# A change to a kernel

A Trainium2 kernel in raw Bass. Each change is traced through the code before it is run; then its result is given, and at the end why.

## The inputs

From the reference program:

~~~python
kernel_name = 'mk_gnn_ffn_d1_gnn_r8_cf3b71'
~~~

The reference program's inputs, by name, type and shape:

~~~text
x: float32 [12500, 256]
src: int32 [212500]
dst: int32 [212500]
L0_gnn_W1: float32 [256, 256]
L0_gnn_b1: float32 [256]
L0_gnn_W2: float32 [256, 256]
L0_gnn_b2: float32 [256]
L0_gnn_gamma1: float32 [256]
L0_gnn_beta1: float32 [256]
L0_gnn_gamma2: float32 [256]
L0_gnn_beta2: float32 [256]
L0_ffn_router_w1: float32 [256, 128]
L0_ffn_router_b1: float32 [128]
L0_ffn_router_w2: float32 [128, 6]
L0_ffn_router_b2: float32 [6]
L0_ffn_expert_w1: float32 [6, 256, 256]
L0_ffn_expert_b1: float32 [6, 256]
L0_ffn_expert_w2: float32 [6, 256, 256]
L0_ffn_expert_b2: float32 [6, 256]
L0_ffn_expert_w3: float32 [6, 256, 256]
L0_ffn_expert_b3: float32 [6, 256]
~~~

## The kernel

This version passes the check below. Parts that the changes do not touch are left out, as marked.

~~~python
from contextlib import ExitStack
import numpy as np
import concourse.bass as bass
from concourse import mybir
F32 = mybir.dt.float32
BF16 = mybir.dt.bfloat16
I32 = mybir.dt.int32
U32 = mybir.dt.uint32
ALU = mybir.AluOpType
ACT = mybir.ActivationFunctionType
AX = mybir.AxisListType
RMAX = bass.bass_isa.ReduceOp.max
RADD = bass.bass_isa.ReduceOp.add
P = 128
RB = 112
BPC = 4
CH = RB * BPC
EC = P
CPG = 4
GE = EC * CPG
WIN = 64
GWIN = 256
# ... lines 23 to 25 left out
SLOTS = 8
BIG = float(1 << 20)
EPS = 1e-5
def sizes(n_nodes, n_edges):
    n_chunks = -(-n_nodes // CH)
# ... lines 31 to 36 left out
def wait(eng, sem, value):
    if not isinstance(value, int) or value > 0:
        eng.wait_ge(sem, value)
def hold(eng):
    eng.nop(nofuse=True)
class Chain:
    def __init__(self, eng, sem):
        self.eng, self.sem, self.base, self.n = eng, sem, 0, 0
# ... lines 45 to 50 left out
def gnn_moe(nc, N, E, x, src, dst, W1, b1, W2, b2, gamma1, beta1, gamma2, beta2,
            rw1, rb1, rw2, rb2, ew1, eb1, ew2, eb2, ew3, eb3, out):
    D = x.shape[1]
    KH = D // P
    NX = ew1.shape[0]
    NCH, NG, NT, STRIDE = sizes(N, E)
    STRIDES = NG // STRIDE
    NPAD = NCH * CH
    NBLK = NCH * BPC
    NW = -(-NPAD // GWIN)
    WIDTH = max(NPAD, NW * GWIN)
    WMAX = NPAD - WIN
# ... lines 63 to 69 stand in the diff
    DBASE = 4 if DSTEPS % 4 == 0 else 2
    HWIN = 12
    NBASE = DSTEPS // DBASE
    BASE_GROUPS = NG // NBASE
    LATE = 2 * min(4, NCH // 6, WIDTH // (2 * BPC * (D + 9)))
    EARLY = NCH - LATE
    ROW = D + 8
    XR = NPAD + TOK
    DUOS = [(a, b) for a in range(NX) for b in range(a + 1, NX)]
    NDUO = len(DUOS)
    TILES = (NPAD + NDUO * (TOK - 1)) // TOK
# ... lines 81 to 87 stand in the diff
    with ExitStack() as ctx:
        def sb(name, shape, dt=F32):
            return ctx.enter_context(nc.sbuf_tensor(name, shape, dt))
        def sem(name):
            return ctx.enter_context(nc.semaphore(name))
        def sems(name, n):
            return [sem(f"{name}{i}") for i in range(n)]
        acc = sb("acc", [P, KH, WIDTH])
        dinvT = sb("dinvT", [P, WIDTH])
# ... lines 97 to 104 stand in the diff
        wconv = sb("wconv", [P, 2, KH, D])
        vec = sb("vec", [P, 6, KH])
        ident = sb("ident", [P, P])
        iota_bf = sb("iota_bf", [P, GWIN], BF16)
        idx_stage = sb("idx_stage", [P, 2, SLOTS], I32)
        relk = sb("relk", [P, CPG])
        wrow = sb("wrow", [1, NT * P], I32)
        bnst = sb("bnst", [P, KH, NCH, 6])
        ln_part = sb("ln_part", [RB, 3, BPC])
        ln_mean = sb("ln_mean", [RB, NBLK])
        ln_rstd = sb("ln_rstd", [RB, NBLK])
        ln_tmp = sb("ln_tmp", [RB, 3, NBLK])
        dcol = sb("dcol", [RB, NBLK])
        dn = sb("dn", [NBLK, RB])
        wlo = sb("wlo", [P, NT])
        whi = sb("whi", [P, NT])
        w_int = sb("w_int", [P, NT], I32)
        flags = sb("flags", [P, 4])
        bad_int = sb("bad_int", [P, 1], I32)
        bn_mv = sb("bn_mv", [P, KH, 2])
        bn_sc = sb("bn_sc", [P, 4, KH])
        marker = sb("marker", [P, 2, 5])
        win_rows = sb("win_rows", [WIN, 2, D])
        ps = ctx.enter_context(nc.psum_tensor("ps", [P, 8, 512], F32))
# ... lines 129 to 135 left out
        iota_i = accflat[:, 5 * TE:5 * TE + GWIN].bitcast(I32)
        lent = [5 * TE + GWIN]
# ... lines 138 to 143 left out
        dstT_i, digit_i = lend(4 * TG * CPG).bitcast(I32), lend(4 * TG * CPG).bitcast(I32)
        loT, hiT = lend(2 * TG * CPG).bitcast(BF16), lend(2 * TG * CPG).bitcast(BF16)
        hrT = lend(2 * TG * CPG).bitcast(BF16)
# ... lines 147 to 153 left out
        oh_win = [oh_hi[u % 2][:, u // 2 * HWIN:(u // 2 + 1) * HWIN, :] for u in range(DBASE)]
        rel3 = relT.rearrange("p (g j) -> p g j", j=CPG)
        src3 = srcT.bitcast(I32).rearrange("p (g j) -> p g j", j=CPG)
# ... lines 157 to 178 stand in the diff
            def take(self, parts, *shape):
                n = int(np.prod(shape))
                a = self.mem[0:parts, self.at:self.at + n]
                self.at += n
                assert self.at <= self.mem.shape[1]
# ... lines 184 to 188 left out
        B2 = 2 * BPC
        EA, EB = 2 * KH * D + 2 * KH + 1, KH * D + D
        old_dinv = Region(dinvT)
        x_in = [[xbuf[0:RB, 0, :, :], xbuf[0:RB, 1, :, :]], [old_dinv.take(RB, BPC, D) for _ in range(2)]]
        xhat = [old_dinv.take(RB, BPC, D) for _ in range(2)]
        rhT = old_dinv.take(P, CH)
# ... lines 195 to 209 left out
        old_rows = Region(dinvT[:, 0:4 * BPC * D])
        reached = old_rows.take(1, NDUO, LEVELS)
        behind, jump = old_rows.take(1, TILES, NDUO), old_rows.take(1, TILES, NDUO)
        old_ring, old_tables = Region(ring), Region(tables)
        xrow = [mem.take(RB, B2, ROW) for mem in (old_ring, old_tables, old_dinv, old_dinv)]
# ... lines 215 to 239 left out
        def w_of(u, x, m, k, n0, n1):
            at = (0, KH * D, EA)[m] + k * D
            return we[u][x][:, at + n0:at + n1]
# ... lines 243 to 254 left out
        stat_x_in, stats_done = sems("stat_x_in", 2), sem("stats_done")
# ... lines 256 to 258 left out
        got = sems("got", SLOTS)
        stage_ready, chunks_used = sem("stage_ready"), sem("chunks_used")
        oh_fast, ev_fast = sem("oh_fast"), sem("ev_fast")
        win_kept, win_turned = sem("win_kept"), sem("win_turned")
        oh_gen, mm_gen, ev_gen, rk_gen = sems("oh_gen", 2), sems("mm_gen", 2), sems("ev_gen", 2), sems("rk_gen", 2)
# ... lines 264 to 270 stand in the diff
        relu_done, y_ready, y_kept, y_turned = sem("relu_done"), sem("y_ready"), sem("y_kept"), sem("y_turned")
        xhat_done, zb_done, z_turned, x1_done = sem("xhat_done"), sem("zb_done"), sem("z_turned"), sem("x1_done")
# ... lines 273 to 275 left out
        xf_done, z_added = sems("xf_done", 2), sem("z_added")
# ... lines 277 to 279 left out
        routed_out = sems("routed_out", XBUFS)
        ln_bias_ready = sem("ln_bias_ready")
        masks_made, ones_made, counted, fill_ready, filled = sem("masks_made"), sem("ones_made"), sem("counted"), sem("fill_ready"), sem("filled")
        tiles_known, rows_in = sem("tiles_known"), sems("rows_in", 2)
# ... lines 284 to 286 left out
        y_biased, y_weighted, ids_ready, added = sem("y_biased"), sem("y_weighted"), sem("ids_ready"), sems("added", 2)
        NCONST = 2 + 6
        NROUTER, NEXPERT = 4, 4 * NX + 2 * KH
        GATHERS = NG * CPG
        STAGES = GATHERS // SLOTS + 2
        L1, L2 = 0, 1
        def nodes(ap, t):
            return ap[bass.ds(t * CH, CH), :].rearrange("(b p) f -> p b f", p=RB)
        def in_pairs(eng, body, last=PAIRS):
            for u in range(2):
                body(u, u)
            if last > 1:
                with eng.Fori(1, last) as i:
                    for u in range(2):
                        body(i * 2 + u, u)
        def turned_rows(q):
            return ps[0:RB, 2 * q:2 * q + 2, :].rearrange("p a (b f) -> p (a b) f", b=2)
        def in_fours(eng, body, first=0, last=NCH):
            for t in range(first, 4):
                body(t, t % 4)
            if NCH > 8:
                with eng.Fori(1, NCH // 4 - 1) as i:
                    for q in range(4):
                        body(i * 4 + q, q)
            for t in range(max(NCH - 4, 4), last):
                body(t, t % 4)
        def strides(eng, fours, end, middle=None):
            per = STRIDE // 4
            def stride(g):
                at = 0
                if isinstance(g, int) and g == 0:
                    fours(0)
                    at = 1
                for upto, then in ((per // 2, middle), (per, end)):
                    if upto > at:
# ... lines 322 to 324 left out
                        at = upto
# ... lines 326 to 358 left out
        def _(sp):
# ... lines 360 to 372 left out
            def stat_load(t, u):
                wait(sp, stats_done, t - 1)
                sp.dma_start(xbuf[0:RB, u, :, :], nodes(x, t)).then_inc(stat_x_in[u], 16)
            def late_load(n):
                sp.dma_start(x_late[:, bass.ds(n * BPC, BPC), :], nodes(x, EARLY + n)).then_inc(late_in, 16)
            for u in range(2):
                stat_load(u, u)
            with sp.Fori(1, LATE + 1) as i:
# ... lines 381 to 383 left out
            if LATE + 1 < EARLY // 2:
                with sp.Fori(LATE + 1, EARLY // 2) as i:
# ... lines 386 to 388 left out
            sp.dma_start(dinv_dram.rearrange("(h l) -> h l", l=P), dg[:, :]).then_inc(dn_in, 16)
            sp.wait_ge(dn_in, 16)
# ... lines 391 to 408 stand in the diff
                sp.wait_ge(stored[q], 16 * (NCH // 4))
            dinv_row = dinv_dram.rearrange("(o n) -> o n", o=1)
            DINV_STEP = 2 * STRIDE * CPG // NCH
# ... lines 412 to 423 stand in the diff
                sp.dma_start(rw1_sb, rw1.rearrange("(k p) n -> p k n", p=P)).then_inc(router_in, 16)
                sp.dma_start(rb1_sb, rb1.rearrange("(p o) -> p o", o=1)).then_inc(router_in, 16)
                sp.dma_start(rw2_sb, rw2).then_inc(router_in, 16)
                sp.dma_start(rb2_sb, rb2.rearrange("(o n) -> o n", o=1).to_broadcast([RB, NX])).then_inc(router_in, 16)
            def x_load(t, q):
                wait(sp, x1_done, t - 3)
                sp.dma_start(x_in[q // 2][q % 2], nodes(x, t)).then_inc(x_in_sem[q], 16)
            for q in range(4):
                x_load(q, q)
            with sp.Fori(1, NCH // 4) as i:
# ... lines 434 to 436 left out
            for e in range(NX):
                for w, at in ((ew1, 0), (ew2, KH * D), (ew3, EA)):
                    sp.dma_start(wx[:, e, at:at + KH * D].rearrange("p (k n) -> p k n", k=KH),
                                 w[e, :, :].rearrange("(k p) n -> p k n", p=P)).then_inc(experts_in, 16)
                sp.dma_start(wx[:, e, EA + KH * D:EA + EB], eb3[e:e + 1, :].to_broadcast([P, D])).then_inc(experts_in, 16)
            with nc.allow_non_contiguous_dma(reason="small vectors, one feature a partition"):
                for b_d, at in ((eb1, 2 * KH * D), (eb2, 2 * KH * D + KH)):
                    for k in range(KH):
                        sp.dma_start(wx[:, :, at + k], b_d[:, k * P:(k + 1) * P].rearrange("e p -> p e")).then_inc(experts_in, 16)
            sp.wait_ge(tiles_known, 1)
            tails = [sp.value_load(tail_int[0:1, e:e + 1], min_val=e * XR, max_val=e * XR + NPAD) for e in range(NDUO)]
# ... lines 448 to 451 left out
            for tail in tails:
                sp.dma_start(routed[bass.ds(tail, TOK), :].rearrange(whole, b=TB), fill_flat).then_inc(filled, 16)
# ... lines 454 to 456 left out
            def tile_load(s, u):
                wait(sp, y_biased, 3 * s - 5 if not isinstance(s, int) or s >= 2 else 0)
                hold(sp)
                at = sp.value_load(tile_at_int[0:1, bass.ds(s, 1)], min_val=0, max_val=NDUO * XR)
                sp.dma_start(tile_rows[u].rearrange("p b f -> p (b f)"),
                             routed[bass.ds(at, TOK), :].rearrange(whole, b=TB)).then_inc(rows_in[u], 16)
# ... lines 463 to 467 left out
        def _(pool):
            pool.memset(ident[:, :], 0.0).then_inc(ident_ready, 1)
            pool.iota(iota_i, pattern=[[1, GWIN]], base=0, channel_multiplier=0).then_inc(iota_ready, 1)
# ... lines 471 to 479 left out
            def gathers(layer):
                done = layer * GATHERS
                for q in range(4):
                    pool.wait_ge(stored[q], 16 * (NCH // 4) * (layer + 1))
                def gather(i, u, first):
                    c0 = i * (2 * SLOTS) + u * SLOTS
                    pool.wait_ge(stage_ready, i * 2 + u + 1 + layer * STAGES)
                    for s in range(SLOTS):
                        wait(pool, chunks_used, c0 + s - SLOTS + 1 + done)
# ... lines 489 to 500 left out
            def keep_y(t, u):
                pool.wait_ge(y_ready, t + 1)
                hold(pool)
                pool.tensor_copy(acc[:, :, bass.ds(t * CH, CH)], ybuf[u]).then_inc(y_kept, 1)
# ... lines 505 to 532 left out
            def put_rows(s, u):
                pool.wait_ge(y_weighted, s + 1)
                wait(pool, added[1 - u], 16 * TB * (half(s - 1, 1 - u) + 1) if not isinstance(s, int) or s > 0 else 0)
                hold(pool)
                for b in range(TB):
                    pool.indirect_dma_start(
                        out=out, out_offset=bass.IndirectOffsetOnAxis(ap=out_idx[:, u, b:b + 1], axis=0),
# ... lines 540 to 544 left out
        def _(act):
            act.wait_ge(dst_turned, 1)
            for n in range(NT):
                ng = min(P, TG - n * P)
                turned = ps[:, NT + n, :].rearrange("p (j g) -> p g j", j=CPG)
                last = act.activation(src3[:, n * P:n * P + ng, :], turned[:, 0:ng, :], ACT.Copy)
# ... lines 551 to 553 left out
            def row_stats(t, u):
# ... lines 555 to 558 left out
                for b in range(BPC):
# ... lines 560 to 562 left out
                act.activation(ln_mean[:, bass.ds(t * BPC, BPC)], ln_part[:, 0, :], ACT.Copy, scale=1.0 / D)
                row_steps.step(act.activation(ln_part[:, 1, :], ln_part[:, 0, :], ACT.Copy, scale=-1.0 / D))
                hold(act)
                for b in range(BPC):
# ... lines 567 to 570 left out
                act.activation(ln_tmp[:, 0, bass.ds(t * BPC, BPC)], ln_part[:, 2, :], ACT.Copy, scale=1.0 / D).then_inc(stats_done, 1)
            in_pairs(act, row_stats, EARLY // 2)
            act.wait_ge(root_wanted, 1)
# ... lines 574 to 602 stand in the diff
                    wait(act, chunks_used, (i - 1) * (2 * SLOTS) + u * SLOTS + SLOTS + done)
                    hold(act)
                    act.activation(idx_stage[:, u, :], srcidx[:, bass.ds(i * (2 * SLOTS) + u * SLOTS, SLOTS)],
                                   ACT.Copy).then_inc(stage_ready, 1)
# ... lines 607 to 609 left out
                def keep_window(g, u):
                    act.wait_ge(chunks_used, (g + 1) * CPG + done)
                    wait(act, win_turned, g - 1 + layer * NG if not isinstance(g, int) or g > 1 else 0)
                    hold(act)
                    act.activation(win_rows[:, u, :], ps[0:WIN, u, 0:D], ACT.Copy).then_inc(win_kept, 1)
# ... lines 615 to 619 left out
                def add_bias(t):
                    act.wait_ge(lin_scaled[layer], t + 1)
                    hold(act)
                    for k in range(KH):
                        last = act.activation(acc[:, k, bass.ds(t * CH, CH)], lin_tmp[:, k, :], ACT.Identity,
                                              bias=vec[:, 3 * layer, k:k + 1])
                    last.then_inc(lin_biased[layer], 1)
                def stride_end(g):
                    if not isinstance(g, int) or g >= 3:
# ... lines 629 to 634 left out
                with act.Else():
                    stages(0)
                    with act.Fori(1, NG // 4 + 1) as i:
                        stages(i)
                    with act.Fori(0, NCH) as t:
# ... lines 640 to 647 left out
            act.wait_ge(bn_ready, 1)
            def relu(t):
                for k in range(KH):
# ... lines 651 to 673 stand in the diff
            act.wait_ge(ln_bias_ready, 1)
            def norm_x(t, u, par):
                act.wait_ge(x_in_sem[par * 2 + u], 16 * (NCH // 4 + t // 4 + 1))
                wait(act, x1_done, t - 1)
                hold(act)
                for b in range(BPC):
                    at = t * BPC + b
                    last = act.activation(xhat[u][:, b, :], x_in[par][u][:, b, :], ACT.Identity,
                                          bias=ln_bias[:, bass.ds(at, 1)], scale=ln_rstd[:, bass.ds(at, 1)])
                last.then_inc(xhat_done, 1)
            def norm_x1(p, q):
# ... lines 685 to 687 left out
                for b in range(BPC):
                    at = BPC + b
                    last = act.activation(rbuf[0:RB, 1, b, :], xrow[q][:, at, 0:D], ACT.Identity,
                                          bias=shift8[:, at:at + 1], scale=rstd8[:, at:at + 1])
                last.then_inc(xf_done[1], 1)
            def batch_norm2(t, u):
                wait(act, z_turned, t - 1)
                hold(act)
                for k in range(KH):
                    last = act.activation(zb[u][:, k, :], acc[:, k, bass.ds(t * CH, CH)], ACT.Identity,
                                          bias=bn_sc[:, 3, k:k + 1], scale=bn_sc[:, 2, k:k + 1])
                last.then_inc(zb_done, 1)
            def keep_xfT(t):
# ... lines 701 to 703 left out
                act.activation(xfT, ps[:, 4:4 + KH, 0:CH], ACT.Copy).then_inc(xfT_done, 1)
            def router_hidden(t):
# ... lines 706 to 708 left out
                act.activation(rhT, ps[:, 6, 0:CH], ACT.Relu, bias=rb1_sb[:, 0:1]).then_inc(rhT_done, 1)
# ... lines 710 to 745 left out
            def take_hidden(s, u, x, e):
# ... lines 747 to 752 left out
                act.activation(we[u][x][:, 0:EA].unsqueeze(1), wx[:, bass.ds(e, 1), 0:EA], ACT.Copy).then_inc(expert_a, 1)
            def take_last(s, u, x, e):
# ... lines 755 to 758 left out
                act.activation(we[u][x][:, EA:EA + EB].unsqueeze(1), wx[:, bass.ds(e, 1), EA:EA + EB], ACT.Copy).then_inc(expert_b, 1)
            def keep_xT(s):
# ... lines 761 to 763 left out
                act.activation(xT, ps[:, 0, :].rearrange("p (k n) -> p k n", k=KH), ACT.Copy).then_inc(xT_done, 1)
            def hidden(layer, s, u, x):
                done, used, hT, out_sem = ((l1_done, (l2_done, 4 * s + 2 * x - 2), h1T, h1_act),
                                           (l2_done, (l3_done, 2 * s + x - 1), h2T, h2_act))[layer]
                if not isinstance(s, int) or s > 0:
# ... lines 769 to 797 left out
        def _(dve):
            chain = Chain(dve, dve_chain)
# ... lines 800 to 805 stand in the diff
            dve.memset(marker[:, 0, 3:4], 0.0).then_inc(edges_ready, 1)
            step(dve.tensor_scalar(tmp_f, dst_f, 0.0, BIG, ALU.is_lt, ALU.mult))
# ... lines 808 to 811 left out
            step(dve.tensor_tensor(whi[:, :], whi[:, :], wlo[:, :], ALU.subtract))
            dve.wait_ge(group_ready, 1)
            step(dve.tensor_copy(group_f, group_i))
            step(dve.tensor_scalar(group_lo, group_f, CH / STRIDE, -float(CH), ALU.mult, ALU.add))
# ... lines 816 to 820 left out
            step(dve.tensor_scalar(flags[:, 2:3], flags[:, 1:2], float(WIN), None, ALU.is_lt))
# ... lines 822 to 825 left out
            def keep_table(table):
                for n in range(NT):
                    ng = min(P, TG - n * P)
                    turned = ps[:, n, :].rearrange("p (j g) -> p g j", j=CPG)
# ... lines 830 to 832 left out
            for n in range(NT):
                last = dve.tensor_scalar(dst_f[:, n, :], dst_f[:, n, :], wlo[:, n:n + 1], None, ALU.subtract)
            last.then_inc(rel_ready, 1)
            keep_table(dstT_i.rearrange("p (g j) -> p g j", j=CPG)).then_inc(dst_kept, 1)
# ... lines 837 to 852 left out
            dve.tensor_tensor(hrT[:, 0:NG * CPG].rearrange(by_base, b=NBASE), hiT[:, 0:NG * CPG].rearrange(by_base, b=NBASE),
                              base_f.unsqueeze(2).to_broadcast([P, NBASE, DBASE * DCH]), ALU.subtract).then_inc(base_ready, 1)
            dve.wait_ge(base_ready, 1)
            def deg_step(d, u, high, oh, before):
# ... lines 857 to 862 left out
                dve.tensor_tensor(oh, iota_rep[:, 0:width, :],
                                  high[:, here].unsqueeze(1).to_broadcast([P, width, DCH]), ALU.is_equal).then_inc(deg_onehot, 1)
# ... lines 865 to 903 left out
            step(mean_var(st_late, sum_late, dif_late, m2_late, ln_mean[:, NBLK - LATE_BLOCKS:NBLK],
# ... lines 905 to 913 left out
            def aggregate(run):
                def sums(at, width):
                    return acc[:, :, bass.ds(at, width)]
                def partial(u, width):
                    return ps[:, 2 * u:2 * u + KH, 0:width]
                def make_onehot(g, u):
                    for j in range(CPG):
                        last = dve.tensor_scalar(onehot[:, u, j, 0:WIN], iota_bf[:, 0:WIN],
                                                 relT[:, bass.ds(g * CPG + j, 1)], None, ALU.is_equal)
                    last.then_inc(oh_fast, 1)
                def fast(g, u):
                    dve.wait_ge(chunks_used, (g + 1) * CPG + run * GATHERS)
                    hold(dve)
                    make_onehot(g + 2, u)
                    w = dve.value_load(wrow[0:1, bass.ds(g, 1)], min_val=0, max_val=WMAX)
                    dve.wait_ge(win_turned, g + 1 + run * NG)
                    wait(dve, ev_fast, g + run * NG if not isinstance(g, int) or g > 0 else 0)
                    dve.tensor_tensor(sums(w, WIN), sums(w, WIN), ps[:, 2 + u, 0:KH * WIN].rearrange("p (k w) -> p k w", k=KH),
                                      ALU.add).then_inc(ev_fast, 1)
                def general(g):
                    dve.wait_ge(rk_gen[run], g * (NW + 1) + 1)
                    hold(dve)
                    dve.tensor_copy(relk[:, :], relT[:, bass.ds(g * CPG, CPG)]).then_inc(rk_gen[run], 1)
                    with dve.Fori(0, NW) as k:
                        s = g * NW + k
                        dve.wait_ge(rk_gen[run], g * (NW + 1) + k + 2)
# ... lines 940 to 946 stand in the diff
                        dve.wait_ge(mm_gen[run], s + 2)
                        dve.wait_ge(ev_gen[run], s + 1)
                        hold(dve)
                        dve.tensor_tensor(sums(k * GWIN, GWIN), sums(k * GWIN, GWIN), partial(0, GWIN),
                                          ALU.add).then_inc(ev_gen[run], 1)
                    dve.memset(marker[:, run, 2:3], 0.0).then_inc(chunks_used, CPG)
                def scale(t, bank=4):
# ... lines 954 to 957 left out
                    part = dinvT[:, bass.ds(t * CH, CH)].unsqueeze(1).to_broadcast([P, KH, CH])
                    dve.tensor_tensor(lin_tmp, ps[:, bank:bank + KH, 0:CH], part, ALU.mult).then_inc(lin_scaled[run], 1)
                def stats(t, width=CH):
                    dve.wait_ge(lin_biased[run], t + 1)
                    hold(dve)
                    for k in range(KH):
                        last = dve.bn_stats(bnst[:, k, bass.ds(t, 1), :].rearrange("p o s -> p (o s)"),
                                            acc[:, k, bass.ds(t * CH, width)])
# ... lines 966 to 969 left out
                def stride_end(g):
                    if not isinstance(g, int) or g >= 2:
                        scale(g - 2)
                    if not isinstance(g, int) or g >= 3:
# ... lines 974 to 984 left out
                with dve.Else():
# ... lines 986 to 988 left out
                    with dve.Fori(0, NG) as g:
# ... lines 990 to 993 left out
                    with dve.Fori(1, NCH) as t:
# ... lines 995 to 1005 left out
                dve.tensor_tensor(bn_sc[:, 3, :], vec[:, 3 * run + 2, :], bn_sc[:, 3, :], ALU.subtract).then_inc(bn_ready, 1)
            dve.wait_ge(dn_turned, 1)
            step(dve.tensor_copy(dcol[:, :], ps[0:RB, 7, 0:NBLK]))
# ... lines 1009 to 1038 stand in the diff
            def y_cols(t, u):
                dve.wait_ge(relu_done, t + 1)
                wait(dve, y_turned, t - 1)
# ... lines 1042 to 1063 stand in the diff
            dve.memset(ones_bf, 1.0).then_inc(ones_made, 1)
            dve.tensor_scalar(region_start, iota_bf[0:RB, 0:NDUO], float(XR), None, ALU.mult)
            dve.wait_ge(masks_made, 4)
# ... lines 1067 to 1069 left out
            step(dve.tensor_tensor(ln_bias, ln_mean[:, :], ln_rstd[:, :], ALU.mult))
# ... lines 1071 to 1074 left out
            def x1_rows(t, u, par, p, q):
                x1 = xrow[q][:, u * BPC:(u + 1) * BPC, 0:D]
# ... lines 1077 to 1088 left out
                for b in range(BPC):
                    last = dve.bn_stats(st8[:, u * BPC + b, :], x1[:, b, :])
# ... lines 1091 to 1120 left out
            def route1(i):
# ... lines 1122 to 1127 left out
                dve.tensor_tensor(lg, lg, over(lmax), ALU.subtract).then_inc(sh_done, 1)
# ... lines 1129 to 1133 left out
            def route2(i):
# ... lines 1135 to 1142 left out
                dve.tensor_tensor(gap, pmax2, pmax, ALU.subtract).then_inc(gap_done, 1)
                rstep(dve.tensor_tensor(duo, which1, which2, ALU.add))
                dve.tensor_tensor(mb_bf, across(duo_mark), duo.to_broadcast([RB, B2, NDUO]), ALU.is_equal).then_inc(mb_ready, 1)
# ... lines 1146 to 1285 left out
        def _(pe):
            def turn(out, in_, last_sem=None):
                n = in_.shape[0]
                return pe.transpose(out, in_, ident[0:n, 0:n])
# ... lines 1290 to 1311 left out
            with pe.Fori(0, NBASE) as b:
                base = pe.value_load(base_i[0:1, bass.ds(b, 1)], min_val=0, max_val=NHI - 1)
                for k in range(DBASE):
                    pe.wait_ge(deg_onehot, b * DBASE + k + 1)
                    hold(pe)
                    for j in range(DCH // 2):
                        last = pair_product(k, j, oh_win[k], bass.ds(base, HWIN), False, False)
# ... lines 1319 to 1329 left out
            with pe.If(uncounted == 1):
                for u in range(2):
                    deg_product(u, u, first=u == 0, final=False)
                if DSTEPS > 4:
                    with pe.Fori(1, DSTEPS // 2 - 1) as i:
# ... lines 1335 to 1347 left out
            bad = pe.value_load(bad_int[0:1, 0:1], min_val=0, max_val=1)
            def aggregate(run):
# ... lines 1350 to 1359 stand in the diff
                def turn_window(g, u):
                    pe.wait_ge(win_kept, g + 1 + run * NG)
                    wait(pe, ev_fast, g - 1 + run * NG if not isinstance(g, int) or g > 1 else 0)
                    hold(pe)
                    for k in range(KH):
                        last = turn(ps[:, 2 + u, k * WIN:(k + 1) * WIN], win_rows[:, u, k * P:(k + 1) * P])
                    last.then_inc(win_turned, 1)
                def fast(i, q):
                    g, u = i * 4 + q, q % 2
                    pe.wait_ge(oh_fast, g + 1 + run * (NG + 2))
# ... lines 1370 to 1379 stand in the diff
                    g = i * 2 + u
                    for j in range(CPG):
                        landed(u * CPG + j, i)
                    hold(pe)
                    with pe.Fori(0, NW) as k:
# ... lines 1385 to 1387 left out
                        for j in range(CPG):
                            last = product(j, u * CPG + j)
                        last.then_inc(mm_gen[run], 1)
                def lin_part(t, m, bank=4):
                    for k in range(KH):
                        last = pe.matmul(ps[:, bank + m, 0:CH], wconv[:, run, k, m * P:(m + 1) * P],
                                         acc[:, k, bass.ds(t * CH, CH)], start=k == 0, stop=k == KH - 1)
# ... lines 1395 to 1407 left out
                def stride_middle(g):
                    if not isinstance(g, int) or g >= 2:
                        pe.wait_ge(ev_fast, g * STRIDE + run * NG)
                        lin_begin(g - 2)
                def stride_end(g):
                    if not isinstance(g, int) or g >= 2:
# ... lines 1414 to 1423 left out
                with pe.Else():
                    with pe.Fori(0, NG // 2) as i:
# ... lines 1426 to 1429 left out
                    with pe.Fori(1, NCH) as t:
                        lin(t)
            pe.wait_ge(dn_in, 32)
            turn(ps[0:RB, 7, 0:NBLK], dn[:, :]).then_inc(dn_turned, 1)
            def v_turn(t, q):
                pe.wait_ge(v_ready, t + 1)
# ... lines 1436 to 1442 stand in the diff
            pe.wait_ge(v_kept, NCH)
# ... lines 1444 to 1457 stand in the diff
            def turn_z(t, u):
                pe.wait_ge(zb_done, t + 1)
                wait(pe, z_added, t - 1)
                hold(pe)
                for b in range(BPC):
                    for k in range(KH):
                        at = (b % 2) * D + k * P
                        last = turn(ps[0:RB, 2 * u + b // 2, at:at + P], zb[u][:, k, b * RB:(b + 1) * RB])
                last.then_inc(z_turned, 1)
            def router(t, u, q):
# ... lines 1468 to 1470 left out
                for b in range(BPC):
                    for k in range(KH):
                        last = turn(ps[:, 4 + k, b * RB:(b + 1) * RB], rbuf[0:RB, u, b, k * P:(k + 1) * P])
                last.then_inc(x_turned, 1)
            def router_mm(t):
# ... lines 1476 to 1478 left out
                for k in range(KH):
                    last = pe.matmul(ps[:, 6, 0:CH], rw1_sb[:, k, :], xfT[:, k, :], start=k == 0, stop=k == KH - 1)
                last.then_inc(rh_done, 1)
            def router_logits(t, u):
# ... lines 1483 to 1485 left out
                for b in range(BPC):
                    at = (u * BPC + b) * 8
                    last = pe.matmul(ps[0:RB, 7, at:at + NX], rhT[:, b * RB:(b + 1) * RB], rw2_sb, start=True, stop=True)
# ... lines 1489 to 1534 left out
            def hidden(layer, s, u, x):
                if layer == 0:
                    pe.wait_ge(xT_done, s + 1)
                    pe.wait_ge(expert_a, 2 * s + x + 1)
                    for f in (h2_act, h2_dve):
                        wait(pe, f, 2 * s + x - 1 if not isinstance(s, int) or s > 0 else 0)
# ... lines 1541 to 1603 left out
~~~

## The check

Each version is built for the chip and then run in the instruction-level simulator with its race detector on. The run must end, and the outputs must be finite and agree with the reference within bounds. A version can fail by a data race, a semaphore race, a deadlock, NaN or inf, wrong values, a read of memory that it has not written, or a refusal by the build. The simulator fills memory that was never written with NaN and refuses most reads of bytes that still belong to an earlier tile.

## Change 1, to the kernel above

~~~diff
--- before.py
+++ after.py
@@ -63,7 +63,6 @@
     TG = min(NT * P, NG + 32)
     TAIL = N - (NCH - 1) * CH
     PAIRS = NCH // 2
-    PARTS = 3
     LOW = P // 2
     NHI = NPAD // LOW
     DSTEPS = NG * CPG // DCH
@@ -81,7 +80,7 @@
     TILES += TILES % 2
     LEVELS = -(-NPAD // TOK)
     assert D == 256 and 3 <= STRIDES <= NCH + 1 and PAIRS >= 4 and NPAD % P == 0 and NHI <= GWIN and LATE < EARLY // 2 and NHI >= 2 * HWIN and NHI % 2 == 0 and NHI // 2 <= P and 2 * (NHI + HWIN) <= 512 and DSTEPS >= 4 and NBLK <= P and NT <= 4 and 0 < TAIL <= CH and rw1.shape[1] == P and TILES <= GWIN and NX <= 8 and KH * TOK <= 512 and TB * D <= 512
-    t_dram = [nc.dram_tensor(f"messages_{n}", (NPAD, PARTS * D), BF16, kind="Internal").ap() for n in (1, 2)]
+    t_dram = [nc.dram_tensor(f"messages_{n}", (NPAD, D), F32, kind="Internal").ap() for n in (1, 2)]
     routed = nc.dram_tensor("routed_rows", (NDUO * XR + TOK, ROW), F32, kind="Internal").ap()
     w_dram = nc.dram_tensor("window_starts", (NT * P,), I32, kind="Internal").ap()
     dinv_dram = nc.dram_tensor("dinv_row", (NPAD,), F32, kind="Internal").ap()
@@ -97,8 +96,8 @@
         tables = sb("tables", [P, 2 * max(TG * CPG, KH * 2 * CH)])
         relT = tables[:, 0:TG * CPG]
         srcT = tables[:, TG * CPG:2 * TG * CPG]
-        ring = sb("ring", [P, SLOTS * PARTS * D // 2])
-        onehot_mem = sb("onehot_mem", [P, 2 * CPG * GWIN // 2])
+        ring = sb("ring", [P, max(SLOTS * D, 2 * BPC * (D + 8) + KH * CH)])
+        onehot_mem = sb("onehot_mem", [P, CPG * GWIN])
         rows_mem = sb("rows_mem", [P, 4 * BPC * D])
         xbuf = rows_mem[:, 0:2 * BPC * D].rearrange("p (u b f) -> p u b f", u=2, b=BPC)
         rbuf = rows_mem[:, 2 * BPC * D:4 * BPC * D].rearrange("p (u b f) -> p u b f", u=2, b=BPC)
@@ -157,22 +156,19 @@
         srcidx = srcT.bitcast(I32)
         dg = ring[0:NHI // 2, 0:P]
         counted_in = ring[:, P:P + 2 * NHI].rearrange("p (j h) -> p j h", j=2)
-        ring_bf = ring[:, :].bitcast(BF16)
-        slots = ring_bf.rearrange("p (s f) -> p s f", s=SLOTS)
-        onehot = onehot_mem[:, :].bitcast(BF16).rearrange("p (u j w) -> p u j w", u=2, j=CPG)
+        slots = ring[:, 0:SLOTS * D].rearrange("p (s f) -> p s f", s=SLOTS)
+        onehot = onehot_mem[:, 0:2 * CPG * WIN].rearrange("p (u j w) -> p u j w", u=2, j=CPG)
+        onehot_gen = onehot_mem[:, :].rearrange("p (j w) -> p j w", j=CPG)
         lin_tmp = rbuf[:, 0, :, :].rearrange("p b f -> p (b f)")[:, 0:KH * CH].rearrange("p (k n) -> p k n", k=KH)
-        PART = BPC * PARTS * D // 2
-        y_parts = [mem[0:RB, n * PART:(n + 1) * PART].bitcast(BF16).rearrange("p (b f) -> p b f", b=BPC)
-                   for mem in (ring, rows_mem) for n in range(2)]
-        ybuf = [mem[:, at:at + KH * CH].rearrange("p (k n) -> p k n", k=KH) for mem, at in ((onehot_mem, 0), (rows_mem, 2 * PART))]
+        y_row = [mem[0:RB, n * BPC * D:(n + 1) * BPC * D].rearrange("p (b f) -> p b f", b=BPC)
+                 for mem in (ring, rows_mem) for n in range(2)]
+        ybuf = [mem[:, at:at + KH * CH].rearrange("p (k n) -> p k n", k=KH) for mem, at in ((onehot_mem, 0), (rows_mem, 2 * BPC * D))]
         v_row = [buf[0:RB, u, :, :] for buf in (xbuf, rbuf) for u in range(2)]
         LATE_BLOCKS = LATE * BPC
         x_late = dinvT[0:RB, 0:LATE_BLOCKS * D].rearrange("p (b f) -> p b f", f=D)
         st_late = dinvT[0:RB, LATE_BLOCKS * D:LATE_BLOCKS * (D + 6)].rearrange("p (b s) -> p b s", s=6)
         sum_late, dif_late, m2_late = [dinvT[0:RB, LATE_BLOCKS * (D + n):LATE_BLOCKS * (D + n + 1)] for n in (6, 7, 8)]
-        v_left = [dinvT[0:RB, q * BPC * D:(q + 1) * BPC * D].rearrange("p (b f) -> p b f", b=BPC) for q in range(4)]
-        v_parts = [dinvT[0:RB, 4 * BPC * D + q * BPC * PARTS * D // 2:4 * BPC * D + (q + 1) * BPC * PARTS * D // 2].bitcast(BF16)
-                   .rearrange("p (b f) -> p b f", b=BPC) for q in range(4)]
+        v_out = [dinvT[0:RB, q * BPC * D:(q + 1) * BPC * D].rearrange("p (b f) -> p b f", b=BPC) for q in range(4)]
         class Region:
             def __init__(self, mem, start=0):
                 self.mem, self.at = mem, start
@@ -264,7 +260,7 @@
         agg_done = sem("agg_done")
         x_in_sem = sems("x_in", 4)
         v_ready, v_turned, v_kept = sem("v_ready"), sem("v_turned"), sem("v_kept")
-        hi_done, r1_done, mid_done, lo_done = sems("hi_done", 2), sems("r1_done", 2), sems("mid_done", 2), sems("lo_done", 2)
+        y_copied = sem("y_copied")
         stored = sems("stored", 4)
         lin_done, lin_scaled, lin_biased = sems("lin_done", 2), sems("lin_scaled", 2), sems("lin_biased", 2)
         bn_var, bn_sd, bn_ready = sem("bn_var"), sem("bn_sd"), sem("bn_ready")
@@ -391,18 +387,17 @@
             sp.dma_start(dn[:, :], dinv_dram.rearrange("(n p) -> n p", p=RB)).then_inc(dn_in, 16)
             sp.wait_ge(stats_done, EARLY)
             def v_load(t, q):
-                wait(sp, v_turned, t - 3)
-                wait(sp, r1_done[0], t - 3)
+                wait(sp, v_ready, t - 3)
                 sp.dma_start(v_row[q], nodes(x, t)).then_inc(x_in_sem[q], 16)
             def v_store(t, q):
-                sp.wait_ge(lo_done[0], t + 1)
-                sp.dma_start(nodes(t_dram[0], t), v_parts[q]).then_inc(stored[q], 16)
+                sp.wait_ge(v_ready, t + 1)
+                sp.dma_start(nodes(t_dram[0], t), v_out[q]).then_inc(stored[q], 16)
             for q in range(4):
                 v_load(q, q)
             with sp.Fori(1, NCH // 4) as i:
                 for q in range(4):
+                    v_store(i * 4 + q - 4, q)
                     v_load(i * 4 + q, q)
-                    v_store(i * 4 + q - 4, q)
             for q in range(4):
                 v_store(NCH - 4 + q, q)
             for q in range(4):
@@ -412,12 +407,13 @@
             def dinv_load(t):
                 wait(sp, chunks_used, t * DINV_STEP)
                 sp.dma_start(dinvT[:, bass.ds(t * CH, CH)], dinv_row[:, bass.ds(t * CH, CH)].to_broadcast([P, CH])).then_inc(dinv_in, 16)
+            sp.wait_ge(v_turned, NCH)
             dinv_load(0)
             with sp.Fori(1, NCH) as t:
                 dinv_load(t)
             def y_store(t, q):
-                sp.wait_ge(lo_done[1], t + 1)
-                sp.dma_start(nodes(t_dram[1], t), y_parts[q]).then_inc(stored[q], 16)
+                sp.wait_ge(y_copied, t + 1)
+                sp.dma_start(nodes(t_dram[1], t), y_row[q]).then_inc(stored[q], 16)
             in_fours(sp, y_store)
             sp.wait_ge(lin_scaled[1], NCH)
             with nc.allow_non_contiguous_dma(reason="small vectors, one feature a partition"):
@@ -574,29 +570,11 @@
             act.activation(dg, dg, ACT.Sqrt).then_inc(root_done, 1)
             act.wait_ge(root_wanted, 2)
             act.activation(ln_rstd[:, :], ln_tmp[:, 0, :], ACT.Sqrt).then_inc(root_done, 1)
-            def v_high(t, q):
-                act.wait_ge(v_ready, t + 1)
-                wait(act, stored[q], 16 * (t // 4))
-                hold(act)
-                act.activation(v_parts[q][:, :, 0:D], v_row[q], ACT.Copy).then_inc(hi_done[0], 1)
-            def v_middle(t, q):
-                act.wait_ge(r1_done[0], t + 1)
-                hold(act)
-                act.activation(v_parts[q][:, :, D:2 * D], v_left[q], ACT.Copy).then_inc(mid_done[0], 1)
             def v_keep(t, q):
                 act.wait_ge(v_turned, t + 1)
                 hold(act)
                 act.activation(acc[:, :, bass.ds(t * CH, CH)], ps[:, 2 * q:2 * q + KH, 0:CH], ACT.Copy).then_inc(v_kept, 1)
-            def v_step(t, q):
-                ends = isinstance(t, int)
-                if not ends or t > 0:
-                    v_middle(t - 1, (q - 1) % 4)
-                if not ends or t + 1 < NCH:
-                    v_high(t + 1, (q + 1) % 4)
-                v_keep(t, q)
-            v_high(0, 0)
-            in_fours(act, v_step)
-            v_middle(NCH - 1, 3)
+            in_fours(act, v_keep)
             def aggregate(layer):
                 done = layer * GATHERS
                 def stage(i, u):
@@ -651,23 +629,8 @@
                     part = acc[:, k, bass.ds(t * CH, CH)]
                     last = act.activation(part, part, ACT.Relu, bias=bn_sc[:, 3, k:k + 1], scale=bn_sc[:, 2, k:k + 1])
                 last.then_inc(relu_done, 1)
-            def y_step(t, q):
-                ends = isinstance(t, int)
-                if not ends or t > 0:
-                    act.wait_ge(r1_done[1], t)
-                    hold(act)
-                    act.activation(y_parts[(q - 1) % 4][:, :, D:2 * D], turned_rows((q - 1) % 4), ACT.Copy).then_inc(mid_done[1], 1)
-                act.wait_ge(y_turned, t + 1)
-                wait(act, stored[q], 16 * (NCH // 4 + t // 4))
-                hold(act)
-                act.activation(y_parts[q][:, :, 0:D], turned_rows(q), ACT.Copy).then_inc(hi_done[1], 1)
-                if not ends or t + 2 < NCH:
-                    relu(t + 2)
-            relu(0)
-            relu(1)
-            in_fours(act, y_step)
-            act.wait_ge(r1_done[1], NCH)
-            act.activation(y_parts[3][:, :, D:2 * D], turned_rows(3), ACT.Copy).then_inc(mid_done[1], 1)
+            with act.Fori(0, NCH) as t:
+                relu(t)
             aggregate(L2)
             act.wait_ge(bn_ready, 2)
             act.wait_ge(router_in, 16 * NROUTER)
@@ -800,6 +763,7 @@
             step = chain.step
             dve.wait_ge(iota_ready, 1)
             dve.tensor_copy(iota_bf[:, :], iota_i).then_inc(iota_bf_ready, 1)
+            dve.memset(ring[:, SLOTS * D:], 0.0)
             dve.wait_ge(edges_in, 32)
             dve.tensor_copy(src_f, src_i)
             step(dve.tensor_copy(dst_f, dst_i))
@@ -940,7 +904,7 @@
                         dve.wait_ge(mm_gen[run], s + 1)
                         hold(dve)
                         for j in range(CPG):
-                            last = dve.tensor_scalar(onehot[:, 0, j, :], iota_bf[:, :], relk[:, j:j + 1], None, ALU.is_equal)
+                            last = dve.tensor_scalar(onehot_gen[:, j, :], iota_bf[:, :], relk[:, j:j + 1], None, ALU.is_equal)
                         last.then_inc(oh_gen[run], 1)
                         dve.wait_ge(oh_gen[run], s + 1)
                         dve.tensor_scalar(relk[:, :], relk[:, :], float(GWIN), None, ALU.subtract).then_inc(rk_gen[run], 1)
@@ -1009,30 +973,15 @@
             step(dve.tensor_tensor(dcol[:, :], dcol[:, :], ln_rstd[:, :], ALU.mult))
             def v_rows(t, q):
                 dve.wait_ge(x_in_sem[q], 16 * (t // 4 + 1))
+                wait(dve, stored[q], 16 * (t // 4))
+                wait(dve, v_turned, t - 3)
                 hold(dve)
                 for b in range(BPC):
                     at = t * BPC + b
-                    last = dve.tensor_scalar(v_row[q][:, b, :], v_row[q][:, b, :], ln_mean[:, bass.ds(at, 1)],
+                    last = dve.tensor_scalar(v_out[q][:, b, :], v_row[q][:, b, :], ln_mean[:, bass.ds(at, 1)],
                                              dcol[:, bass.ds(at, 1)], ALU.subtract, ALU.mult)
                 last.then_inc(v_ready, 1)
-            def v_rest(t, q):
-                dve.wait_ge(hi_done[0], t + 1)
-                wait(dve, lo_done[0], t - 3)
-                dve.tensor_tensor(v_left[q], v_row[q], v_parts[q][:, :, 0:D], ALU.subtract).then_inc(r1_done[0], 1)
-            def v_low(t, q):
-                dve.wait_ge(mid_done[0], t + 1)
-                dve.tensor_tensor(v_parts[q][:, :, 2 * D:3 * D], v_left[q], v_parts[q][:, :, D:2 * D],
-                                  ALU.subtract).then_inc(lo_done[0], 1)
-            def v_step(t, q):
-                ends = isinstance(t, int)
-                if not ends or t + 1 < NCH:
-                    v_rows(t + 1, (q + 1) % 4)
-                v_rest(t, q)
-                if not ends or t > 0:
-                    v_low(t - 1, (q - 1) % 4)
-            v_rows(0, 0)
-            in_fours(dve, v_step)
-            v_low(NCH - 1, 3)
+            in_fours(dve, v_rows)
             dve.wait_ge(consts_in, 16 * NCONST)
             dve.wait_ge(v_kept, NCH)
             aggregate(L1)
@@ -1042,22 +991,15 @@
                 wait(dve, y_kept, t - 1)
                 dve.tensor_tensor(ybuf[u], acc[:, :, bass.ds(t * CH, CH)],
                                   dinvT[:, bass.ds(t * CH, CH)].unsqueeze(1).to_broadcast([P, KH, CH]), ALU.mult).then_inc(y_ready, 1)
-            def y_low(t, q):
-                dve.wait_ge(mid_done[1], t + 1)
+            def y_step(t, q):
+                if not isinstance(t, int) or t + 1 < NCH:
+                    y_cols(t + 1, (q + 1) % 2)
+                dve.wait_ge(y_turned, t + 1)
+                dve.wait_ge(stored[q], 16 * (NCH // 4 + t // 4))
                 hold(dve)
-                dve.tensor_tensor(y_parts[q][:, :, 2 * D:3 * D], turned_rows(q), y_parts[q][:, :, D:2 * D], ALU.subtract).then_inc(lo_done[1], 1)
-            def y_step(t, q):
-                ends = isinstance(t, int)
-                if not ends or t + 1 < NCH:
-                    y_cols(t + 1, (q + 1) % 2)
-                if not ends or t > 0:
-                    y_low(t - 1, (q - 1) % 4)
-                dve.wait_ge(hi_done[1], t + 1)
-                hold(dve)
-                dve.tensor_tensor(turned_rows(q), turned_rows(q), y_parts[q][:, :, 0:D], ALU.subtract).then_inc(r1_done[1], 1)
+                dve.tensor_copy(y_row[q], turned_rows(q)).then_inc(y_copied, 1)
             y_cols(0, 0)
             in_fours(dve, y_step)
-            y_low(NCH - 1, 3)
             dve.wait_ge(y_kept, NCH)
             aggregate(L2)
             step(dve.memset(run_bf, 0.0))
@@ -1350,10 +1292,8 @@
                 done = run * GATHERS
                 def product(j, s):
                     for k in range(KH):
-                        for n in range(PARTS):
-                            last = pe.matmul(ps[:, k, 0:GWIN], slots[:, s, n * D + k * P:n * D + (k + 1) * P],
-                                             onehot[:, 0, j, 0:GWIN], start=j == 0 and n == 0,
-                                             stop=j == CPG - 1 and n == PARTS - 1)
+                        last = pe.matmul(ps[:, k, 0:GWIN], slots[:, s, k * P:(k + 1) * P], onehot_gen[:, j, :],
+                                         start=j == 0, stop=j == CPG - 1)
                     return last
                 def landed(s, use):
                     pe.wait_ge(got[s], 16 * (use + done // SLOTS + 1))
@@ -1370,10 +1310,8 @@
                     for j in range(CPG):
                         s = (q * CPG + j) % SLOTS
                         landed(s, i * 2 + (q * CPG + j) // SLOTS)
-                        for n in range(PARTS):
-                            last = pe.matmul(ps[0:WIN, u, 0:D], onehot[:, u, j, 0:WIN], slots[:, s, n * D:(n + 1) * D],
-                                             start=j == 0 and n == 0, stop=j == CPG - 1 and n == PARTS - 1)
-                        last.then_inc(chunks_used, 1)
+                        pe.matmul(ps[0:WIN, u, 0:D], onehot[:, u, j, 0:WIN], slots[:, s, :],
+                                  start=j == 0, stop=j == CPG - 1).then_inc(chunks_used, 1)
                     if not isinstance(g, int) or g > 0:
                         turn_window(g - 1, 1 - u)
                 def general(i, u):
@@ -1436,7 +1374,7 @@
                 wait(pe, v_kept, t - 3)
                 for b in range(BPC):
                     for k in range(KH):
-                        last = turn(ps[:, 2 * q + k, b * RB:(b + 1) * RB], v_row[q][:, b, k * P:(k + 1) * P])
+                        last = turn(ps[:, 2 * q + k, b * RB:(b + 1) * RB], v_out[q][:, b, k * P:(k + 1) * P])
                 last.then_inc(v_turned, 1)
             in_fours(pe, v_turn)
             pe.wait_ge(consts_in, 16 * NCONST)
@@ -1444,14 +1382,14 @@
             aggregate(L1)
             def y_turn(t, q):
                 pe.wait_ge(y_ready, t + 1)
-                wait(pe, lo_done[1], t - 3)
+                wait(pe, y_copied, t - 3)
                 for b in range(BPC):
                     for k in range(KH):
                         at = (b % 2) * D + k * P
                         last = turn(ps[0:RB, 2 * q + b // 2, at:at + P], ybuf[q % 2][:, k, b * RB:(b + 1) * RB])
                 last.then_inc(y_turned, 1)
             in_fours(pe, y_turn)
-            pe.wait_ge(lo_done[1], NCH)
+            pe.wait_ge(y_copied, NCH)
             aggregate(L2)
             pe.wait_ge(router_in, 16 * NROUTER)
             pe.wait_ge(ones_made, 2)
~~~

### Trace

1. Hunks in order.
- `PARTS` goes. `t_dram` becomes `(NPAD, D)` F32.
- `ring` becomes `max(SLOTS*D, 2*BPC*(D+8)+KH*CH)` columns. `onehot_mem` becomes `CPG*GWIN` columns.
- Views: `slots`, `onehot`, `onehot_gen` and `y_row` are F32. `ybuf[1]` moves to rows_mem column `2*BPC*D`. `v_out` replaces `v_left` and `v_parts` in dinvT.
- Semaphores `hi_done`, `r1_done`, `mid_done`, `lo_done` go; `y_copied` comes.
- SP: `v_load` and `v_store` wait on `v_ready`, store before load; `v_turned >= NCH` precedes `dinv_load`; `y_store` waits on `y_copied`.
- ACT: only `v_keep` stays in phase v, only a `relu` loop in phase y.
- DVE: a memset of the ring tail, `onehot_gen` in `general`, a new `v_rows`, and `y_step` with one copy.
- PE: one F32 matmul per product; `v_turn` reads `v_out`; `y_turn` waits on `y_copied`.

2. Sizes. D=256, so KH=2 and CH=448. The ring is max(2048, 2112+896) = 3008 columns, formerly 8*768/2 = 3072. `onehot_mem` is 1024 columns, formerly 2*4*256/2 = 1024. `onehot` takes 512 and `onehot_gen` all 1024. `ybuf[0]` takes 896 of 1024. `ybuf[1]` takes rows_mem 2048..2943 of 4096. `v_out` ends at dinvT column 4096, where `v_parts` ran to 10240. The printed `old_ring` take is 8*264 = 2112; another 896 fits, and `take` asserts the bound. SBUF does not grow.

3. Ring tail. Could `xrow[0]`, columns 0..2111, read unwritten bytes now that gathers fill only 0..2047? `dve.memset(ring[:, SLOTS * D:], 0.0)` writes 2048..3007 on all partitions. `dg` (0..127) and `counted_in` (128 to at most 640, since NHI <= GWIN) lie below it, so the memset damages neither. The first 2048 columns are written by the gathers and by `y_row`. The bytes are defined.

4. Phase v, first trips. `v_load(0..3)` wait for values at most 0 and fill `v_row[0..3]`. `v_rows(0)` waits x_in_sem[0] >= 16, skips stored 0 and v_turned -3, writes `v_out[0]` and raises v_ready to 1. PE turns it into banks 0 and 1, and ACT's `v_keep` copies it out. `v_store(0)` waits v_ready >= 1. Trip i=1, q=0: `v_store(0)`, then `v_load(4)` waiting v_ready >= 1. Is `v_row[0]` free then? Its only reader is now `v_rows(0)`, because PE reads `v_out`. It is free.

5. `v_rows(4)` overwrites `v_out[0]`: stored[0] >= 16 closes the store's read, v_turned >= 1 closes the PE read. A middle trip, t=9, q=1: x_in_sem[1] >= 48, stored[1] >= 32, v_turned >= 6. Chunk 5 is the sixth turned, so that is exact. Could two DMAs in flight share stored[q]? `v_store(t+4)` follows v_ready t+5, which follows stored[q] reaching 16*(t//4+1). Only one is in flight, so the Trainium skill's DMA warning about shared semaphores is met. The same holds for x_in_sem[q].

6. Cycle in phase v? `v_rows(t)` needs load t, store t-4 and turn t-4. Load t needs only `v_rows(t-4)`; SP issues store t-4 before it, and that needs v_ready t-3. `v_turn(t)` needs v_ready t+1 and v_kept t-3. Every edge points backwards, so the loop moves. The last store, NCH-1, is awaited through `stored[q], 16 * (NCH // 4)`.

7. `v_out` over `x_late` in dinvT: `v_left` was formerly written there by DVE after hi_done, and that wait is gone. Who read those bytes last? The readers of `x_late` are not printed; the printed `mean_var(st_late, ...)` runs on DVE under `step` after them, and later `step(dve.tensor_tensor(dcol...))` precedes `v_rows`. The Trainium skill makes the VectorE queue strict FIFO, and these reads precede the write behind completed steps. Lines 865 to 903 are partly left out; nothing printed shows another engine reading `x_late`.

8. Bank 7 holds dn's transpose. `v_turn(3)` writes banks 6 and 7, but needs v_ready 4, after DVE's stepped copy of `dcol`. No collision.

9. dinv over `v_out`: the stores are awaited on all four semaphores, the PE reads by `sp.wait_ge(v_turned, NCH)`. Both readers are covered.

10. Aggregation. Fast: onehot [128,64] F32 against slots [128,256] F32 gives 64 x 256 in bank u; start at j=0, stop at j=3. Both operands F32, output one KiB per partition. General: slots [128,128] against `onehot_gen` [128,256], banks k=0,1, each with its own start. DVE rewrites `onehot_gen` only after `mm_gen[run], s + 1`. chunks_used still counts one per chunk, so GATHERS holds. The gather lines 489 to 500 are left out; slot and table rows both have 256 F32 elements.

11. Phase y. `y_cols(0)`, then step 0: `y_cols(1)` (relu_done 2), y_turned >= 1, stored[0] >= 16*(NCH//4), copy of banks 0 and 1 into `y_row[0]`, y_copied 1. At t=4 stored[0] must be 16*(NCH//4+1), which `y_store(0)` gives. PE's `y_turn(4)` waits y_copied >= 1 before rewriting banks 0 and 1. `y_cols(t+1)` needs y_turned t and y_kept t, both earlier. The last step skips `y_cols(NCH)`. The shapes match: [112,4,256] on both sides, one PSUM input, F32 output to SBUF.

12. `ybuf[1]` now coincides with `lin_tmp` (2048..2943). L1's last reader of `lin_tmp` is ACT's bias, before lin_biased and so before bn_ready and relu_done; then `y_cols(1)` writes. For L2, DVE has waited y_turned for every t and `y_kept, NCH` before `scale`. Both directions are ordered.

13. ACT's removed waits in phase y: y_turned, stored and r1_done. ACT may enter L2 early. `stage` waits chunks_used GATHERS-8 and up, `keep_window` waits L2's chunks_used, which PE raises after `y_copied, NCH`, and `add_bias` waits lin_scaled[1]. `relu` runs ahead on acc chunks; Pool's `keep_y` rewrites a chunk only after y_ready, itself after relu_done. Nothing relied on the dropped waits.

14. Ring and xbuf reuse in L2: Pool waits stored for both layers before it gathers, so `y_row[0..1]` has been read. `x_load` into xbuf waits lin_scaled[1], which comes after those gathers, hence after the stores of `y_row[2..3]`.

15. Values: F32 messages replace a three-way BF16 split, so nothing is lost. The one-hot values 0 and 1 are exact.

16. No fault follows from the printed lines. The riskiest new access is `v_rows` writing `v_out[q]` beneath a store and a PE read; `wait(dve, stored[q], 16 * (t // 4))` with `wait(dve, v_turned, t - 3)` closes it. What remains is a left-out line using a removed name or the ring tail. A pass is expected.

Verdict before the run: it passes the check (chance of passing: 86 in 100).

### Result

The version passed the check. It also gave the right result on a Trainium2 chip.

## Why change 1 passed

A near version read memory that it had not written, or went out of bounds:

~~~text
RuntimeError: Attempt to read data for sbuf tensor ring (id: 9) accessed memory that's partially uninitialized
~~~

From that version to this one:

~~~diff
--- before.py
+++ after.py
@@ -764,4 +764,5 @@
             dve.wait_ge(iota_ready, 1)
             dve.tensor_copy(iota_bf[:, :], iota_i).then_inc(iota_bf_ready, 1)
+            dve.memset(ring[:, SLOTS * D:], 0.0)
             dve.wait_ge(edges_in, 32)
             dve.tensor_copy(src_f, src_i)
~~~

The place most easily broken is the tail of `ring`. Before the change, `slots` covered `ring` exactly: 8 × 768 BF16 elements are 3072 F32 columns, so the gathers' destination spanned all of it. Now `slots` ends at `SLOTS * D` = 2048, while `ring` has max(2048, 8·264 + 896) = 3008 columns. No gather reaches columns 2048 to 3007.

`xrow[0]` is still taken from `old_ring` with `B2 * ROW` = 8 × 264 = 2112 columns, so its last row, 1848 to 2111, crosses the boundary. The printed `x1` view covers only `0:D` of each row, which leaves the last row's eight extra columns, 2104 to 2111, outside it.

`dve.memset(ring[:, SLOTS * D:], 0.0)` is the only line that separates this version from the near one, whose message names `ring` as "partially uninitialized". So some instruction reads tail bytes that nothing else has fully written. Likely it moves whole rows of `xrow[0]`, extra columns included; the message does not name the instruction and those lines are left out. The deciding rule is the check's: a version can fail by a read of memory that it has not written.

The memset comes early in the DVE program and lies above `dg` and `counted_in`, so it damages neither.

The trace in hindsight. The forecast was right. Step 3 decided it: it asked whether `xrow[0]`, columns 0 to 2111, could meet unwritten bytes and closed that with the memset. The near version's message confirms that something in `ring` needs the memset.

One statement is false. Step 7: "Lines 865 to 903 are partly left out"; they are left out entirely, and `mean_var(st_late, ...)` is printed directly after them.

The sizes, semaphore values and column ranges in the other steps recount correctly. Step 16 ranked `v_rows` as the riskiest access and kept the ring tail as an open doubt; the pass settles both for the simulator. Steps 7 and 10 left the late statistics and the gather unseen.

To carry over. When a change shrinks what fills a buffer that is later reused under another view, compare the highest column still written with the highest column the later view reads, unused padding columns included.
